# A change to a kernel

A Trainium2 kernel in raw Bass. Each change is traced through the code before it is run; then its result is given, and at the end why.

## The inputs

From the reference program:

~~~python
kernel_name = 'mk_adj_resnorm_d1_adj_512_bc9177'
_drawn_inputs = setup_inputs
def setup_inputs(seed: int = 0):
    np.random.seed(seed)
    _w = jnp.asarray
    def _rec_inputs():
        import jax
        import jax.numpy as jnp
        _gk = jax.random.key(seed)
        x = 7.22e-05 + 1 * jax.random.normal(jax.random.fold_in(_gk, 1), (16, 1024, 512), jnp.float32)
        _w = (1.0 + jnp.arange(1024, dtype=jnp.float32)) ** -0.5
        _w = _w / _w.mean()
        _pij = jnp.clip(0.00390625 * _w[:, None] * _w[None, :], 0.0, 1.0)
        _a = jax.random.uniform(jax.random.fold_in(_gk, 2), (16, 1024, 1024)) < _pij
        adj = _a.astype(jnp.int32)
        return x, adj
    x, adj = _rec_inputs()
    def _L0_gnn_setup():
        import jax, jax.numpy as jnp
        import numpy as np
        EMBED_DIM = 512
        N_HEADS = 8
        HEAD_DIM = EMBED_DIM // N_HEADS
        NEG_INF = -1000000000.0
        key = jax.random.key(seed)
        ks = jax.random.split(key, 10)
        bs, n_agents = (64, 256)
        inputs = jax.random.normal(ks[0], (bs, n_agents, EMBED_DIM), dtype=jnp.float32)
        adj = jax.random.randint(ks[1], (bs, n_agents, n_agents), 0, 2, dtype=jnp.int32)
        s = 1.0 / np.sqrt(EMBED_DIM)
        Wq = jax.random.normal(ks[2], (EMBED_DIM, EMBED_DIM), dtype=jnp.float32) * s
        Wk = jax.random.normal(ks[3], (EMBED_DIM, EMBED_DIM), dtype=jnp.float32) * s
        Wv = jax.random.normal(ks[4], (EMBED_DIM, EMBED_DIM), dtype=jnp.float32) * s
        Wo = jax.random.normal(ks[5], (EMBED_DIM, EMBED_DIM), dtype=jnp.float32) * s
        bq = jnp.zeros((EMBED_DIM,), jnp.float32)
        bk = jnp.zeros((EMBED_DIM,), jnp.float32)
        bv = jnp.zeros((EMBED_DIM,), jnp.float32)
        bo = jnp.zeros((EMBED_DIM,), jnp.float32)
        return {'inputs': inputs, 'adj': adj, 'Wq': Wq, 'bq': bq, 'Wk': Wk, 'bk': bk, 'Wv': Wv, 'bv': bv, 'Wo': Wo, 'bo': bo}
    _L0_gnn_all = _L0_gnn_setup()
    _L0_gnn_in = {k: v for k, v in _L0_gnn_all.items() if k in ('Wq', 'bq', 'Wk', 'bk', 'Wv', 'bv', 'Wo', 'bo', )}
    del _L0_gnn_all
    return {
        "x": x,
        "adj": adj,
        "L0_gnn_Wq": _L0_gnn_in["Wq"],
        "L0_gnn_bq": _L0_gnn_in["bq"],
        "L0_gnn_Wk": _L0_gnn_in["Wk"],
        "L0_gnn_bk": _L0_gnn_in["bk"],
        "L0_gnn_Wv": _L0_gnn_in["Wv"],
        "L0_gnn_bv": _L0_gnn_in["bv"],
        "L0_gnn_Wo": _L0_gnn_in["Wo"],
        "L0_gnn_bo": _L0_gnn_in["bo"],
    }
def setup_inputs(seed=0):
    import zlib
    import numpy as np
    out = dict(_drawn_inputs(seed))
    spreads = {'L0_gnn_bq': (0.0, 0.348),
     'L0_gnn_bk': (0.0, 0.8),
     'L0_gnn_bv': (0.0, 0.1),
     'L0_gnn_bo': (0.0, 0.1)}
    factors = {}
    for name, (base, spread) in spreads.items():
        noise = np.random.default_rng([zlib.crc32(name.encode()), seed]).standard_normal(out[name].shape)
        drawn = base * np.exp(spread * noise) if base else spread * noise
        out[name] = jnp.asarray(drawn.astype(out[name].dtype))
    for name, factor in factors.items():
        out[name] = (out[name] * factor).astype(out[name].dtype)
    return out
~~~

## The kernel

This version passes the check below. Parts that the changes do not touch are left out, as marked.

~~~python
import concourse.bass as bass
from concourse import mybir
from contextlib import ExitStack
F32 = mybir.dt.float32
# ... lines 5 to 10 stand in the diff
BATCH, N, D = 16, 1024, 512
HEADS = 8
HD = D // HEADS
PAIRS = HEADS // 2
KD = D // P
QT = N // P
HALF = 512
BLK = 32
# ... lines 19 to 25 stand in the diff
def until(engine, sem, r, per, count):
    if not isinstance(r, int):
        engine.wait_ge(sem, r * per + count)
    elif r * per + count > 0:
        engine.wait_ge(sem, r * per + count)
def one(b):
    return slice(b, b + 1) if isinstance(b, int) else bass.ds(b, 1)
def project(nc, xt, wq, bq, wk, bk, wv, bv, qk_all, v_all):
    ROUND = 2
    ROUNDS = BATCH // ROUND
    QK_ITEMS, V_ITEMS = 2 * PAIRS, QT // 2
    PER_HALF = QK_ITEMS + V_ITEMS
    ITEMS = 2 * PER_HALF
    BANKS = 8
    QK_RING, V_RING = 4, 2
    with ExitStack() as ctx:
        def sb(name, shape, dt):
            return ctx.enter_context(nc.sbuf_tensor(name, shape, dt))
        def sem(name):
            return ctx.enter_context(nc.semaphore(name))
        w_raw = sb("w_raw", [P, KD, D], F32)
        w_hi = sb("w_hi", [P, 3, KD, D], F32R)
        w_lo = sb("w_lo", [P, 3, KD, D], F32R)
        bias_qk = sb("bias_qk", [P, 2, PAIRS], F32)
        bias_v = sb("bias_v", [P, D], F32)
        x_raw = sb("x_raw", [P, KD, N], F32)
        xt_hi = sb("xt_hi", [P, 2, KD, N], F32R)
        xt_lo = sb("xt_lo", [P, 2, KD, N], F32R)
        out_qk = sb("out_qk", [P, QK_RING, 2, HALF], F32R)
        out_v = sb("out_v", [P, V_RING, D], F32)
# ... lines 56 to 61 stand in the diff
        x_hi_done = sem("x_hi_done")
        x_split = sem("x_split")
# ... lines 64 to 67 left out
        v_out = [sem(f"v_out{n}") for n in range(V_RING)]
        block = ctx.enter_context(nc.Block())
        def kind(n):
            half, m = n // PER_HALF, n % PER_HALF
# ... lines 72 to 85 left out
        def _(sp):
            def load_x(r, par):
                b = r * ROUND + par
                for half in range(2):
                    cols = slice(half * HALF, (half + 1) * HALF)
                    until(sp, x_split, r, 2 * ROUND, 2 * par + half - 1)
                    sp.nop(nofuse=True)
                    sp.dma_start(x_raw[:, :, cols],
                                 xt[one(b), :, cols].rearrange("o (k p) n -> p (o k) n", p=P)
                                 ).then_inc(x_in[half], 16)
            def load_w(n, w):
                if n:
                    sp.wait_ge(w_lo_done, n)
                sp.dma_start(w_raw[:, :, :], w.rearrange("(k p) n -> p k n", p=P)).then_inc(w_in, 16)
            def store(r, par, n):
                b = r * ROUND + par
                half, qk, tile = kind(n)
                until(sp, emptied, r, ROUND * ITEMS, par * ITEMS + n + 1)
                sp.nop(nofuse=True)
                if qk:
                    which, pair = qk
                    ring = qk_count(n) % QK_RING
                    sp.dma_start(qk_all[one(b), pair, :, 2 * which:2 * which + 2, half * HALF:(half + 1) * HALF]
                                 .rearrange("o p w n -> p (o w) n"),
# ... lines 110 to 117 stand in the diff
                    load_x(r, 0)
                    with nc.allow_non_contiguous_dma(reason="512 bias values, once"):
                        for n, v in enumerate((bq, bk)):
                            sp.dma_start(bias_qk[:, n, :], v.rearrange("(g p) -> p g", p=P)).then_inc(bias_in, 16)
                    sp.dma_start(bias_v[:, :], bv.rearrange("(a n) -> a n", a=1).to_broadcast([P, D])
                                 ).then_inc(bias_in, 16)
                    for n, w in enumerate((wq, wk, wv)):
                        load_w(n, w)
                for n in range(ITEMS):
                    if n == 1 and par == 0:
                        load_x(r, 1)
# ... lines 129 to 143 left out
            for n in range(QK_RING):
                sp.wait_ge(qk_out[n], 16 + BATCH * 2 * QK_ITEMS // QK_RING * 16)
            for n in range(V_RING):
                sp.wait_ge(v_out[n], KB * 16 + BATCH * QT // V_RING * KB * 16)
        @block.tensor
        def _(pe):
# ... lines 150 to 156 left out
            def batch(r, par):
                for n in range(ITEMS):
                    half, qk, tile = kind(n)
                    if n % PER_HALF == 0:
                        until(pe, x_split, r, 2 * ROUND, 2 * par + half + 1)
                    if r is 0 and par == 0 and half == 0 and n in (0, PAIRS, QK_ITEMS):
                        pe.wait_ge(w_lo_done, 1 + n // PAIRS)
# ... lines 164 to 173 left out
        def _(act):
            def split_x(r, par, half):
                until(act, x_in[half], r, 16 * ROUND, 16 * (par + 1))
                until(act, filled, r, ROUND * ITEMS, (par - 2) * ITEMS + (half + 1) * PER_HALF)
                cols = slice(half * HALF, (half + 1) * HALF)
                nc.scalar.activation(xt_hi[:, par, :, cols], x_raw[:, :, cols], ACT.Copy).then_inc(x_hi_done, 1)
            def high(r, par, n):
                half, qk, tile = kind(n)
# ... lines 182 to 188 left out
                nc.scalar.activation(out_qk[:, m % QK_RING, 0, :], bank[n % BANKS][:, :], ACT.Identity,
                                     bias=bias_qk[:, which, pair:pair + 1]).then_inc(high_done, 1)
            def batch(r, par, last=False):
                if r is 0 and par == 0:
# ... lines 193 to 202 stand in the diff
                        split_x(r if par == 0 else r + 1, 1 - par, n // PER_HALF)
            for par in range(ROUND):
                batch(0, par)
            with act.Fori(1, ROUNDS - 1) as r:
# ... lines 207 to 209 left out
            batch(ROUNDS - 1, 1, last=True)
        @block.vector
        def _(dve):
            for n in range(QK_RING):
                dve.nop().then_inc(qk_out[n], 16)
            for n in range(V_RING):
                dve.nop().then_inc(v_out[n], KB * 16)
            def split_x(r, par, half):
                until(dve, x_hi_done, r, 2 * ROUND, 2 * par + half + 1)
                cols = slice(half * HALF, (half + 1) * HALF)
                nc.vector.tensor_tensor(xt_lo[:, par, :, cols], x_raw[:, :, cols],
                                        xt_hi[:, par, :, cols].bitcast(F32), ALU.subtract).then_inc(x_split, 1)
            def empty(r, par, n):
                half, qk, tile = kind(n)
                if qk:
# ... lines 225 to 227 left out
                    nc.vector.scalar_tensor_tensor(out=out_qk[:, m % QK_RING, 1, :], in0=bank[n % BANKS][:, :],
                                                   scalar=bias_qk[:, which, pair:pair + 1],
                                                   in1=out_qk[:, m % QK_RING, 0, :].bitcast(F32),
                                                   op0=ALU.add, op1=ALU.subtract).then_inc(emptied, 1)
                else:
                    until(dve, v_out[tile % V_RING], r, KB * 16 * ROUND * QT // V_RING,
                          KB * 16 + KB * 16 * ((par * QT + tile) // V_RING))
                    until(dve, filled, r, ROUND * ITEMS, par * ITEMS + n + 1)
                    nc.vector.tensor_tensor(out_v[:, tile % V_RING, :], bank[n % BANKS][:, :], bias_v[:, :],
                                            ALU.add).then_inc(emptied, 1)
            def batch(r, par, last=False):
                if r is 0 and par == 0:
# ... lines 240 to 250 stand in the diff
                        split_x(r if par == 0 else r + 1, 1 - par, n // PER_HALF)
            for par in range(ROUND):
                batch(0, par)
            with dve.Fori(1, ROUNDS - 1) as r:
                for par in range(ROUND):
                    batch(r, par)
            batch(ROUNDS - 1, 0)
# ... lines 258 to 293 stand in the diff
        def sem(name):
            return ctx.enter_context(nc.semaphore(name))
        wo_hi = sb("wo_hi", [P, PAIRS, D], F32R)
        wo_lo = sb("wo_lo", [P, PAIRS, D], F32R)
        bias_pad = sb("bias_pad", [P, D], F32R)
# ... lines 299 to 316 stand in the diff
        mean_var = sb("mean_var", [P, Z_RING, 2], F32)
        half_power = sb("half_power", [P, 1], F32)
# ... lines 319 to 326 stand in the diff
        wo_in = sem("wo_in")
        bias_in = sem("bias_o_in")
        consts = sem("consts")
# ... lines 330 to 340 stand in the diff
        exped = sem("exped")
        inverted = sem("inverted")
# ... lines 343 to 348 stand in the diff
        projected = sem("projected")
        clipped = sem("clipped")
        summed = sem("summed")
        stat_done = sem("stat_done")
        ready = sem("ready")
        var_done = sem("var_done")
        std_done = sem("std_done")
        finished = sem("finished")
        z_free = [sem(f"z_free{n}") for n in range(Z_RING)]
# ... lines 358 to 423 stand in the diff
        @block.gpsimd
        def _(pool):
            nc.gpsimd.memset(bias_pad[:, :].bitcast(F32), 0.0).then_inc(consts, 1)
# ... lines 427 to 576 stand in the diff
            act.wait_ge(consts, 4)
# ... lines 578 to 655 stand in the diff
        'L0_gnn_Wo', 'L0_gnn_bo']
# ... lines 657 to 673 left out
~~~

## The check

Each version is built for the chip and then run in the instruction-level simulator with its race detector on. The run must end, and the outputs must be finite and agree with the reference within bounds. A version can fail by a data race, a semaphore race, a deadlock, NaN or inf, wrong values, a read of memory that it has not written, or a refusal by the build. The simulator fills memory that was never written with NaN and refuses most reads of bytes that still belong to an earlier tile.

## Change 1, to the kernel above

~~~diff
--- before.py
+++ after.py
@@ -5,6 +5,7 @@
 F32R = mybir.dt.float32r
 BF16 = mybir.dt.bfloat16
 I32 = mybir.dt.int32
+U8 = mybir.dt.uint8
 ALU = mybir.AluOpType
 ACT = mybir.ActivationFunctionType
 P = 128
@@ -19,7 +20,7 @@
 KB = P // BLK
 FJ = N // BLK
 SCALE = HD ** -0.5
-MASKED = -1e30
+SHRINK = -2.0 ** -80
 LN_EPS = 1e-5
 TERMS = ((0, 0), (0, 1), (1, 0))
 QH, QL, KH, KL = 0, 1, 2, 3
@@ -56,6 +57,7 @@
         bank = [ctx.enter_context(nc.psum_tensor(f"bank{n}", [P, HALF], F32)) for n in range(BANKS)]
         w_in = sem("w_in")
         bias_in = sem("bias_in")
+        bias_done = sem("bias_done")
         w_hi_done = sem("w_hi_done")
         w_lo_done = sem("w_lo_done")
         x_in = [sem(f"x_raw_in{n}") for n in range(2)]
@@ -110,8 +112,8 @@
                                  out_qk[:, ring, :, :].bitcast(F32)).then_inc(qk_out[ring], 16)
                 else:
                     for a in range(KB):
-                        sp.dma_start(v_all[one(b), :, :, KB * tile + a, :].rearrange("o g c d -> c (o g) d"),
-                                     out_v[a * BLK:(a + 1) * BLK, tile % V_RING, :].rearrange("c (g d) -> c g d", g=PAIRS)
+                        sp.dma_start(v_all[one(b), :, :, KB * tile + a, :].rearrange("o h c d -> c (o h) d"),
+                                     out_v[a * BLK:(a + 1) * BLK, tile % V_RING, :].rearrange("c (h d) -> c h d", h=HEADS)
                                      ).then_inc(v_out[tile % V_RING], 16)
             def batch(r, par):
                 if isinstance(r, int) and par == 0:
@@ -193,10 +195,14 @@
                     split_x(0, 0, 0)
                     for n in range(3):
                         act.wait_ge(w_in, 16 * (n + 1))
-                        nc.scalar.activation(w_hi[:, n, :, :], w_raw[:, :, :], ACT.Copy).then_inc(w_hi_done, 1)
+                        nc.scalar.activation(w_hi[:, n, :, :], w_raw[:, :, :], ACT.Copy,
+                                             scale=1.0 if n else SHRINK).then_inc(w_hi_done, 1)
                         if n == 0:
                             split_x(0, 0, 1)
                     act.wait_ge(bias_in, 48)
+                    nc.scalar.activation(bias_qk[:, 0, :], bias_qk[:, 0, :], ACT.Copy, scale=SHRINK
+                                         ).then_inc(bias_done, 1)
+                    act.wait_ge(bias_done, 1)
                 for n in range(ITEMS):
                     high(r, par, n)
                     if n % PER_HALF == 3 and not last:
@@ -240,11 +246,12 @@
                     split_x(0, 0, 0)
                     for n in range(3):
                         dve.wait_ge(w_hi_done, n + 1)
-                        nc.vector.tensor_tensor(w_lo[:, n, :, :], w_raw[:, :, :], w_hi[:, n, :, :].bitcast(F32),
-                                                ALU.subtract).then_inc(w_lo_done, 1)
+                        nc.vector.scalar_tensor_tensor(out=w_lo[:, n, :, :], in0=w_raw[:, :, :],
+                                                       scalar=1.0 if n else SHRINK, in1=w_hi[:, n, :, :].bitcast(F32),
+                                                       op0=ALU.mult, op1=ALU.subtract).then_inc(w_lo_done, 1)
                         if n == 0:
                             split_x(0, 0, 1)
-                    dve.wait_ge(bias_in, 48)
+                    dve.wait_ge(bias_done, 1)
                 for n in range(ITEMS):
                     empty(r, par, n)
                     if n % PER_HALF == 3 and not last:
@@ -258,36 +265,42 @@
             batch(ROUNDS - 1, 1, last=True)
 def attend(nc, x, adj, wo, bo, qk_all, v_all, out):
     FIRST, LAST = 0, BATCH - 1
-    HALVES = 2
-    T = 4
-    UNITS = HALVES * PAIRS
+    T = QT // 2
+    UNITS = HEADS
     STEPS = UNITS * T
     TILES = 2 * STEPS
-    CHUNKS = ((0, 11), (11, 22), (22, FJ))
-    NC = len(CHUNKS)
+    PAIRED = FJ // 2
+    CHUNKS = 2
+    CW = PAIRED // CHUNKS
     AHEAD = 2
     RING = 2
     Z_RING = 2
-    TAIL = 26
+    TAIL = 44
     def out_slot(o):
-        return o // T * (STEPS // HALVES) + 23 + T * (o % T)
-    def outs_of(r, t, shift=0):
-        return [o for o in range(-QT if r is not FIRST else 0, QT) if out_slot(o) + shift == t]
-    def masks_of(r, t, shift=0):
-        return [n for n in range(QT + 1 if r is not LAST else QT // HALVES) if T * n + 1 + shift == t]
+        return o // QT * STEPS + 39 + T * (o % QT)
+    def outs_of(b, t, shift=0):
+        return [o for o in range(-2 * QT if b is not FIRST else 0, QT)
+                if out_slot(o) + shift == t and not (isinstance(b, int) and b * QT + o < 0)]
+    def masks_of(b, t, shift=0):
+        if b is LAST:
+            return []
+        begun = not (isinstance(b, int) and b == LAST - 1)
+        return [n for n in range(QT + begun) if T * n + shift == t]
     def rounds(engine, slot):
         for t in range(-AHEAD, STEPS):
-            slot(FIRST, t)
-        with engine.Fori(1, LAST) as r:
-            for t in range(STEPS):
-                slot(r, t)
+            slot(FIRST, 0, t)
+        for t in range(STEPS):
+            slot(FIRST + 1, 1, t)
+        with engine.Fori(1, BATCH // 2 - 1) as r:
+            for p in range(2):
+                for t in range(STEPS):
+                    slot(r * 2 + p, p, t)
+        for t in range(STEPS):
+            slot(LAST - 1, 0, t)
         for t in range(STEPS + TAIL):
-            slot(LAST, t)
-    def there(r, n, per):
-        return not (r is FIRST and n < 0) and not (r is LAST and n >= per)
-    def q_tile(t):
-        t %= STEPS
-        return t // (T * PAIRS) * T + t % T
+            slot(LAST, 1, t)
+    def there(b, n, per):
+        return not (b is FIRST and n < 0) and not (b is LAST and n >= per)
     with ExitStack() as ctx:
         def sb(name, shape, dt):
             return ctx.enter_context(nc.sbuf_tensor(name, shape, dt))
@@ -299,18 +312,19 @@
         ones = sb("ones", [P, P], F32R)
         q_part = sb("q_part", [P, 2, 2, T * P], F32R)
         k_part = sb("k_part", [P, 2, 2, N], F32R)
-        v_block = sb("v_block", [P, FJ, P], F32)
-        adj_in = sb("adj_in", [P, 2, N], I32)
-        mask = sb("mask", [P, QT, N], BF16)
+        v_block = sb("v_block", [P, 2, FJ, HD], F32)
+        adj_in = sb("adj_in", [P, N], I32)
+        mask = sb("mask", [P, 2, QT, N], U8)
         prob = sb("prob", [P, RING, 2, N], F32)
         neg_max = sb("neg_max", [P, RING, 2], F32)
         row_sum = sb("row_sum", [P, RING, 2], F32)
         row_inv = sb("row_inv", [P, RING, 2], F32)
         neg_one = sb("neg_one", [P, 2], F32)
-        prob_t = sb("prob_t", [P, 2, 2, FJ, T, BLK], F32)
-        att = sb("att", [P, HALVES, PAIRS, T * P], F32)
-        att_hi = sb("att_hi", [P, 2, PAIRS, P], F32R)
-        att_lo = sb("att_lo", [P, 2, PAIRS, P], F32R)
+        prob_t = sb("prob_t", [P, 2, FJ, 2, T, BLK], F32)
+        att = sb("att", [P, 2, PAIRS, N], F32)
+        att_odd = sb("att_odd", [P, N], F32)
+        att_hi = sb("att_hi", [P, PAIRS, P], F32R)
+        att_lo = sb("att_lo", [P, PAIRS, P], F32R)
         x_res = sb("x_res", [P, 2, D], F32)
         z = sb("z", [P, Z_RING, D], F32)
         stats = sb("stats", [P, 6], F32)
@@ -319,8 +333,9 @@
         var_eps = sb("var_eps", [P, 1], F32)
         neg_mean = sb("neg_mean", [P, 1], F32)
         inv_std = sb("inv_std", [P, 1], F32)
-        wo_raw = att[:, 0, :, :]
-        bias_raw = att[:, 1, 0, :]
+        wo_raw = att[:, 0, 0:2, :].rearrange("p a (g n) -> p (a g) n", g=2)
+        bias_raw = att[:, 0, 2, 0:D]
+        adj_first = prob_t[:, 1, :, :, :, :].rearrange("p j e t r -> p (j e t r)").bitcast(I32)
         score = [ctx.enter_context(nc.psum_tensor(f"score{n}", [P, N], F32)) for n in range(2)]
         mixed = ctx.enter_context(nc.psum_tensor("mixed", [P, KB, HALF], F32))
         outp = mixed[:, 0, :]
@@ -330,11 +345,12 @@
         wo_hi_done = sem("wo_hi_done")
         wo_lo_done = sem("wo_lo_done")
         qk_in = [sem(f"qk_in{n}") for n in range(2)]
-        v_in = [sem(f"v_in{n}") for n in range(NC)]
-        adj_in_done = [sem(f"adj_in_done{n}") for n in range(2)]
+        v_in = [sem(f"v_in{n}") for n in range(2)]
+        first_in = sem("first_in")
+        first_made = sem("first_made")
+        adj_done = sem("adj_done")
         x_in = [sem(f"x_in{n}") for n in range(2)]
         edges_made = sem("edges_made")
-        first_made = sem("first_made")
         masks_made = sem("masks_made")
         scored = sem("scored")
         masked = sem("masked")
@@ -343,6 +359,7 @@
         normed = [sem("normed_first"), sem("normed_second")]
         turned = sem("turned")
         part_mixed = sem("part_mixed")
+        halves_kept = sem("halves_kept")
         att_kept = sem("att_kept")
         att_hi_done = sem("att_hi_done")
         att_lo_done = sem("att_lo_done")
@@ -358,66 +375,71 @@
         block = ctx.enter_context(nc.Block())
         def rows_of(t, b, q):
             return t[one(b), q * P:(q + 1) * P, :].rearrange("o p n -> p (o n)")
+        def att_part(par, h):
+            return att[h % 2 * HD:(h % 2 + 1) * HD, par, h // 2, :].rearrange("p (t i r) -> p i t r", t=QT, i=KB)
+        def odd_part(h):
+            return att_odd[h % 2 * HD:(h % 2 + 1) * HD, :].rearrange("p (t i r) -> p i t r", t=QT, i=KB)
+        def mixed_part(odd):
+            return mixed[odd * HD:(odd + 1) * HD, :, 0:QT * BLK].rearrange("p i (t r) -> p i t r", t=QT)
+        def att_tile(par, o):
+            return att[:, par ^ (o // QT & 1), :, o % QT * P:(o % QT + 1) * P]
         @block.sync
         def _(sp):
-            def load_qk(r, u):
-                b, half, g = r + u // UNITS, u % UNITS // PAIRS, u % PAIRS
-                until(sp, scored, r, STEPS, (u - 1) * T)
+            def load_qk(b, u, e):
+                h = u % HEADS
+                rows, of = slice(e * HD, (e + 1) * HD), slice(h % 2 * HD, (h % 2 + 1) * HD)
+                until(sp, scored, b, STEPS, (u - 1) * T)
                 sp.nop(nofuse=True)
-                sp.dma_start(q_part[:, u % 2, :, :].bitcast(F32),
-                             qk_all[one(b), g, :, QH:QL + 1, half * T * P:(half + 1) * T * P]
+                sp.dma_start(q_part[rows, u % 2, :, :].bitcast(F32),
+                             qk_all[one(b + u // UNITS), h // 2, of, QH:QL + 1, e * T * P:(e + 1) * T * P]
                              .rearrange("o p w n -> p (o w) n")).then_inc(qk_in[u % 2], 16)
-                sp.dma_start(k_part[:, u % 2, :, :].bitcast(F32),
-                             qk_all[one(b), g, :, KH:KL + 1, :].rearrange("o p w n -> p (o w) n")
+                sp.dma_start(k_part[rows, u % 2, :, :].bitcast(F32),
+                             qk_all[one(b + u // UNITS), h // 2, of, KH:KL + 1, :].rearrange("o p w n -> p (o w) n")
                              ).then_inc(qk_in[u % 2], 16)
-            def load_v(r, u, c):
-                b, g = r + u // UNITS, u % PAIRS
-                lo, hi = CHUNKS[c]
-                until(sp, part_mixed, r, UNITS * NC, (u - 1) * NC + c + 1)
+            def load_v(b, u, quarters):
+                until(sp, part_mixed, b, UNITS * CHUNKS, (u - 1) * CHUNKS)
                 sp.nop(nofuse=True)
-                for i in range(KB):
-                    sp.dma_start(v_block[i * BLK:(i + 1) * BLK, lo:hi, :],
-                                 v_all[one(b), g, :, lo:hi, :].rearrange("o c j d -> c (o j) d")
-                                 ).then_inc(v_in[c], 16)
-            def load_adj(r, n):
-                if r is FIRST and n < T + 2:
-                    if n > 1:
-                        sp.wait_ge(first_made, n - 1)
-                else:
-                    until(sp, masks_made, r, QT, n - 1 - T)
+                for i in quarters:
+                    sp.dma_start(v_block[i * BLK:(i + 1) * BLK, u % 2, :, :],
+                                 v_all[one(b + u // UNITS), u % HEADS, :, :, :].rearrange("o c j d -> c (o j) d")
+                                 ).then_inc(v_in[u % 2], 16)
+            def load_adj(b, n):
+                until(sp, edges_made, b, QT, n)
                 sp.nop(nofuse=True)
-                sp.dma_start(adj_in[:, n % 2, :], rows_of(adj, r + n // QT, n % QT)).then_inc(adj_in_done[n % 2], 16)
-            def load_x(r, o):
-                until(sp, summed, r, QT, o - 1)
+                sp.dma_start(adj_in[:, :], rows_of(adj, b + 1 + n // QT, n % QT)).then_inc(adj_done, 16)
+            def load_x(b, o):
+                until(sp, summed, b, QT, o - 1)
                 sp.nop(nofuse=True)
-                sp.dma_start(x_res[:, o % 2, :], rows_of(x, r + o // QT, o % QT)).then_inc(x_in[o % 2], 16)
-            def store(r, o):
-                until(sp, finished, r, QT, o + 1)
+                sp.dma_start(x_res[:, o % 2, :], rows_of(x, b + o // QT, o % QT)).then_inc(x_in[o % 2], 16)
+            def store(b, o):
+                until(sp, finished, b, QT, o + 1)
                 sp.nop(nofuse=True)
-                sp.dma_start(rows_of(out, r + o // QT, o % QT), z[:, o % Z_RING, :]).then_inc(z_free[o % Z_RING], 16)
-            load_qk(FIRST, 0)
-            sp.dma_start(wo_raw, wo.rearrange("(g p) n -> p g n", p=P)).then_inc(wo_in, 16)
-            sp.dma_start(bias_raw, bo.rearrange("(a n) -> a n", a=1).to_broadcast([P, D])).then_inc(bias_in, 16)
-            for n in range(T):
-                load_adj(FIRST, n)
-            for c in range(NC):
-                load_v(FIRST, 0, c)
-            load_qk(FIRST, 1)
-            def slot(r, t):
-                if (t + 6) % T == 0:
-                    u = (t + 6) // T
-                    if there(r, u, UNITS) and not (r is FIRST and u < 2):
-                        load_qk(r, u)
-                if (t - 1) % T < NC:
-                    u, c = (t - 1) // T, (t - 1) % T
-                    if there(r, u, UNITS) and not (r is FIRST and u < 1):
-                        load_v(r, u, c)
-                for n in masks_of(r, t, -3):
-                    load_adj(r, T + n)
-                for o in outs_of(r, t, -2):
-                    load_x(r, o)
-                for o in outs_of(r, t, 6):
-                    store(r, o)
+                sp.dma_start(rows_of(out, b + o // QT, o % QT), z[:, o % Z_RING, :]).then_inc(z_free[o % Z_RING], 16)
+            for e in range(2):
+                load_qk(FIRST, 0, e)
+            for t in range(T):
+                for n in (t, t + T):
+                    sp.dma_start(adj_first[:, n * N:(n + 1) * N], rows_of(adj, FIRST, n)).then_inc(first_in, 16)
+                if t == 0:
+                    sp.dma_start(wo_raw, wo.rearrange("(g p) n -> p g n", p=P)).then_inc(wo_in, 16)
+                    sp.dma_start(bias_raw, bo.rearrange("(a n) -> a n", a=1).to_broadcast([P, D])).then_inc(bias_in, 16)
+                sp.wait_ge(first_in, (t + 1) * 32)
+            load_v(FIRST, 0, range(KB))
+            for e in range(2):
+                load_qk(FIRST, 1, e)
+            def slot(b, par, t):
+                u, e = (t + 6) // T, (t + 6) % T
+                if e < 2 and there(b, u, UNITS) and not (b is FIRST and u < 2):
+                    load_qk(b, u, e)
+                u, e = (t + 2) // T, (t + 2) % T
+                if e < 2 and there(b, u, UNITS) and not (b is FIRST and u < 1):
+                    load_v(b, u, (2 * e, 2 * e + 1))
+                for n in masks_of(b, t, -2):
+                    load_adj(b, n)
+                for o in outs_of(b, t, -1):
+                    load_x(b, o)
+                for o in outs_of(b, t, 6):
+                    store(b, o)
             rounds(sp, slot)
             for n in range(Z_RING):
                 sp.wait_ge(z_free[n], 16 + BATCH * QT // Z_RING * 16)
@@ -427,150 +449,159 @@
             nc.gpsimd.memset(ones[:, :].bitcast(F32), 1.0).then_inc(consts, 1)
             nc.gpsimd.memset(half_power[:, :], -0.5).then_inc(consts, 1)
             nc.gpsimd.memset(neg_one[:, :], -1.0).then_inc(consts, 1)
-            def make_mask(r, n):
-                until(pool, adj_in_done[n % 2], r, QT // 2 * 16, (T + n) // 2 * 16 + 16)
-                until(pool, masked, r, TILES, TILES // HALVES * (n // T))
+            def make_mask(b, par, n):
+                until(pool, adj_done, b, QT * 16, (n + 1) * 16)
+                until(pool, masked, b, TILES, 0)
                 pool.nop(nofuse=True)
-                m = mask[:, (T + n) % QT, :]
-                nc.gpsimd.tensor_scalar(m, adj_in[:, n % 2, :], 1.0, 0.0, ALU.min, ALU.max).then_inc(edges_made, 1)
-                until(pool, edges_made, r, QT, n + 1)
+                m = mask[:, 1 - par, n, :]
+                nc.gpsimd.tensor_scalar(m, adj_in[:, :], 1.0, 0.0, ALU.min, ALU.max).then_inc(edges_made, 1)
+                until(pool, edges_made, b, QT, n + 1)
                 pool.nop(nofuse=True)
-                nc.gpsimd.tensor_scalar(m, m, -MASKED, MASKED, ALU.mult, ALU.add).then_inc(masks_made, 1)
-            def invert(r, t):
-                until(pool, exped, r, TILES, 2 * (t + 1))
+                nc.gpsimd.tensor_scalar(m, m, -1.0, 1.0, ALU.mult, ALU.add).then_inc(masks_made, 1)
+            def invert(b, t):
+                until(pool, exped, b, TILES, 2 * (t + 1))
                 nc.gpsimd.tensor_tensor(row_inv[:, t % RING, :], row_sum[:, t % RING, :], neg_one[:, :], ALU.pow
                                         ).then_inc(inverted, 1)
-            def normalise(r, t):
-                until(pool, inverted, r, STEPS, t + 1)
+            def normalise(b, t):
+                until(pool, inverted, b, STEPS, t + 1)
                 pool.nop(nofuse=True)
                 part = prob[:, t % RING, 0, :]
                 nc.gpsimd.tensor_scalar(part, part, row_inv[:, t % RING, 0:1], 1.0, ALU.mult, ALU.mult
                                         ).then_inc(normed[0], 1)
-            def split_low(r, o):
-                until(pool, att_hi_done, r, QT, o + 1)
-                q = o % QT
-                nc.gpsimd.tensor_tensor(att_lo[:, o % 2, :, :], att[:, q // T, :, q % T * P:(q % T + 1) * P],
-                                        att_hi[:, o % 2, :, :].bitcast(F32), ALU.subtract).then_inc(att_lo_done, 1)
-            def add_x(r, o):
+            def add_odd(b, par, g):
+                until(pool, halves_kept, b, 2 * UNITS, 4 * (g + 1))
+                part = att[:, par ^ (g // PAIRS & 1), g % PAIRS, :]
+                nc.gpsimd.tensor_tensor(part, part, att_odd[:, :], ALU.add).then_inc(att_kept, 1)
+            def split_low(b, par, o):
+                until(pool, att_hi_done, b, QT, o + 1)
+                nc.gpsimd.tensor_tensor(att_lo[:, :, :], att_tile(par, o), att_hi[:, :, :].bitcast(F32),
+                                        ALU.subtract).then_inc(att_lo_done, 1)
+            def add_x(b, o):
                 zo = z[:, o % Z_RING, :]
-                until(pool, clipped, r, QT, o + 1)
-                until(pool, x_in[o % 2], r, QT // 2 * 16, (o // 2 + 1) * 16)
+                until(pool, clipped, b, QT, o + 1)
+                until(pool, x_in[o % 2], b, QT // 2 * 16, (o // 2 + 1) * 16)
                 pool.nop(nofuse=True)
                 nc.gpsimd.tensor_tensor(zo, zo, x_res[:, o % 2, :], ALU.add).then_inc(summed, 1)
-            def finish(r, o):
+            def finish(b, o):
                 zo = z[:, o % Z_RING, :]
-                until(pool, ready, r, QT, o + 1)
-                until(pool, finished, r, QT, o)
+                until(pool, ready, b, QT, o + 1)
+                until(pool, finished, b, QT, o)
                 pool.nop(nofuse=True)
                 nc.gpsimd.tensor_scalar(var_eps[:, :], mean_var[:, o % Z_RING, 1:2], LN_EPS, None,
                                         ALU.add).then_inc(var_done, 1)
                 nc.gpsimd.tensor_scalar(neg_mean[:, :], mean_var[:, o % Z_RING, 0:1], -1.0, None,
                                         ALU.mult).then_inc(var_done, 1)
-                until(pool, var_done, r, 2 * QT, 2 * (o + 1))
+                until(pool, var_done, b, 2 * QT, 2 * (o + 1))
                 nc.gpsimd.tensor_tensor(inv_std[:, :], var_eps[:, :], half_power[:, :], ALU.pow).then_inc(std_done, 1)
-                until(pool, std_done, r, QT, o + 1)
+                until(pool, std_done, b, QT, o + 1)
                 pool.nop(nofuse=True)
                 nc.gpsimd.tensor_scalar(zo, zo, neg_mean[:, :], inv_std[:, :], ALU.add, ALU.mult
                                         ).then_inc(finished, 1)
             pool.wait_ge(consts, 4)
-            def slot(r, t):
-                if there(r, t + 1, STEPS):
-                    invert(r, t + 1)
-                    normalise(r, t + 1)
-                for o in outs_of(r, t, -1):
-                    split_low(r, o)
-                for o in outs_of(r, t, 1):
-                    add_x(r, o)
-                for o in outs_of(r, t, 4):
-                    finish(r, o)
-                for n in masks_of(r, t):
-                    make_mask(r, n)
+            def slot(b, par, t):
+                if there(b, t + 1, STEPS):
+                    invert(b, t + 1)
+                    normalise(b, t + 1)
+                g = t // (2 * T) - 1
+                if t % (2 * T) == 2 and there(b, g, PAIRS):
+                    add_odd(b, par, g)
+                for o in outs_of(b, t, -2):
+                    split_low(b, par, o)
+                for o in outs_of(b, t, 1):
+                    add_x(b, o)
+                for o in outs_of(b, t, 4):
+                    finish(b, o)
+                for n in masks_of(b, t):
+                    if n < QT:
+                        make_mask(b, par, n)
             rounds(pool, slot)
         @block.tensor
         def _(pe):
-            def scores(r, t):
-                u = t // T
-                if t % T == 0:
-                    until(pe, qk_in[u % 2], r, UNITS // 2 * 32, (u // 2 + 1) * 32)
-                until(pe, masked, r, TILES, 2 * t)
+            def scores(b, t):
+                u, s = t // T, t % T
+                if s == 0:
+                    until(pe, qk_in[u % 2], b, UNITS // 2 * 64, (u // 2 + 1) * 64)
+                until(pe, masked, b, TILES, 2 * t)
                 for half in range(2):
                     cols = slice(half * HALF, (half + 1) * HALF)
-                    for n, (a, b) in enumerate(TERMS):
-                        for head in range(2):
-                            rows = slice(head * HD, (head + 1) * HD)
-                            last = nc.tensor.matmul(score[head][:, cols],
-                                                    q_part[rows, u % 2, a, t % T * P:(t % T + 1) * P],
-                                                    k_part[rows, u % 2, b, cols],
+                    for n, (a, c) in enumerate(TERMS):
+                        for e in range(2):
+                            rows = slice(e * HD, (e + 1) * HD)
+                            last = nc.tensor.matmul(score[e][:, cols],
+                                                    q_part[rows, u % 2, a, s * P:(s + 1) * P],
+                                                    k_part[rows, u % 2, c, cols],
                                                     start=n == 0, stop=n == len(TERMS) - 1)
                 last.then_inc(scored, 1)
-            def mix(r, u, c):
-                until(pe, v_in[c], r, UNITS * KB * 16, (u + 1) * KB * 16)
+            def mix(b, u, c):
                 if c == 0:
-                    until(pe, turned, r, TILES, (u + 1) * 2 * T)
-                    until(pe, att_kept, r, UNITS, u)
-                for j in range(*CHUNKS[c]):
+                    until(pe, v_in[u % 2], b, UNITS // 2 * KB * 16, (u // 2 + 1) * KB * 16)
+                    until(pe, turned, b, TILES, (u + 1) * 2 * T)
+                    until(pe, halves_kept, b, 2 * UNITS, 2 * u)
+                for j in range(c * CW, (c + 1) * CW):
                     for i in range(KB):
                         rows = slice(i * BLK, (i + 1) * BLK)
-                        for head in range(2):
-                            cols = slice(head * HD, (head + 1) * HD)
-                            last = nc.tensor.matmul(mixed[cols, i, 0:T * BLK], v_block[rows, j, cols],
-                                                    prob_t[rows, u % 2, head, j, :, :].rearrange("p t r -> p (t r)"),
-                                                    start=j == 0, stop=j == FJ - 1)
+                        for odd in range(2):
+                            cols = slice(odd * HD, (odd + 1) * HD)
+                            last = nc.tensor.matmul(mixed[cols, i, 0:QT * BLK], v_block[rows, u % 2, 2 * j + odd, :],
+                                                    prob_t[rows, u % 2, 2 * j + odd, :, :, :]
+                                                    .rearrange("p e t r -> p (e t r)"),
+                                                    start=j == 0, stop=j == PAIRED - 1)
                 last.then_inc(part_mixed, 1)
-            def project_out(r, o):
-                if r is FIRST and o == 0:
+            def project_out(b, o):
+                if b is FIRST and o == 0:
                     pe.wait_ge(wo_lo_done, 2)
-                until(pe, att_lo_done, r, QT, o + 1)
-                until(pe, att_kept, r, UNITS, out_slot(o) // T if r is not LAST else min(out_slot(o) // T, UNITS))
-                att_part, w = (att_hi, att_lo), (wo_hi, wo_lo)
+                until(pe, att_lo_done, b, QT, o + 1)
+                until(pe, halves_kept, b, 2 * UNITS, 2 * (out_slot(o) // T if b is not LAST else min(out_slot(o) // T, UNITS)))
+                parts, w = (att_hi, att_lo), (wo_hi, wo_lo)
                 nc.tensor.matmul(outp, ones[:, :], bias_pad[:, :], start=True, stop=False)
                 terms = [(a, c, g) for a, c in TERMS for g in range(PAIRS)]
                 for n, (a, c, g) in enumerate(terms):
-                    last = nc.tensor.matmul(outp, att_part[a][:, o % 2, g, :], w[c][:, g, :],
+                    last = nc.tensor.matmul(outp, parts[a][:, g, :], w[c][:, g, :],
                                             start=False, stop=n == len(terms) - 1)
                 last.then_inc(projected, 1)
-            def slot(r, t):
-                if there(r, t + AHEAD, STEPS):
-                    scores(r, t + AHEAD)
+            def slot(b, par, t):
+                if there(b, t + AHEAD, STEPS):
+                    scores(b, t + AHEAD)
                 u, c = t // T - 1, t % T
-                if c < NC and there(r, u, UNITS):
+                if c < CHUNKS and there(b, u, UNITS):
                     if c == 0:
-                        for o in outs_of(r, t, 1):
-                            until(pe, clipped, r, QT, o + 1)
-                    mix(r, u, c)
-                for o in outs_of(r, t):
-                    project_out(r, o)
+                        for o in outs_of(b, t, 1):
+                            until(pe, clipped, b, QT, o + 1)
+                    mix(b, u, c)
+                for o in outs_of(b, t):
+                    if b is LAST and o > -QT:
+                        until(pe, clipped, b, QT, o)
+                    project_out(b, o)
             rounds(pe, slot)
         @block.scalar
         def _(act):
-            def exponential(r, t, head):
-                until(act, masked, r, TILES, 2 * t + head + 1)
-                part = prob[:, t % RING, head, :]
-                nc.scalar.activation(part, part, ACT.Exp, bias=neg_max[:, t % RING, head:head + 1], scale=-1.0,
-                                     accum_out=row_sum[:, t % RING, head:head + 1]).then_inc(exped, 1)
-            def normalise(r, t):
-                until(act, inverted, r, STEPS, t + 1)
+            def exponential(b, t, e):
+                until(act, masked, b, TILES, 2 * t + e + 1)
+                part = prob[:, t % RING, e, :]
+                nc.scalar.activation(part, part, ACT.Exp, bias=neg_max[:, t % RING, e:e + 1], scale=-1.0,
+                                     accum_out=row_sum[:, t % RING, e:e + 1]).then_inc(exped, 1)
+            def normalise(b, t):
+                until(act, inverted, b, STEPS, t + 1)
                 part = prob[:, t % RING, 1, :]
                 nc.scalar.activation(part, part, ACT.Copy, scale=row_inv[:, t % RING, 1:2]).then_inc(normed[1], 1)
-            def keep_att(r, u):
-                half, g = u % UNITS // PAIRS, u % PAIRS
-                if r is FIRST and u == 0:
+            def keep_halves(b, par, u):
+                if b is FIRST and u == 0:
                     act.wait_ge(wo_lo_done, 2)
-                until(act, part_mixed, r, UNITS * NC, (u + 1) * NC)
-                if g == 0:
-                    until(act, att_lo_done, r, QT, (u // PAIRS - 1) * T)
-                nc.scalar.activation(att[:, half, g, :].rearrange("p (t i r) -> p i t r", t=T, i=KB),
-                                     mixed[:, :, 0:T * BLK].rearrange("p i (t r) -> p i t r", t=T),
-                                     ACT.Copy).then_inc(att_kept, 1)
-            def split_high(r, o):
-                until(act, att_kept, r, UNITS, (o // T + 1) * PAIRS)
-                until(act, projected, r, QT, o - 1)
-                q = o % QT
-                nc.scalar.activation(att_hi[:, o % 2, :, :], att[:, q // T, :, q % T * P:(q % T + 1) * P],
-                                     ACT.Copy).then_inc(att_hi_done, 1)
-            def clip(r, o):
-                until(act, projected, r, QT, o + 1)
-                until(act, z_free[o % Z_RING], r, QT // Z_RING * 16, (o // Z_RING + 1) * 16)
+                until(act, part_mixed, b, UNITS * CHUNKS, (u + 1) * CHUNKS)
+                if u % UNITS == 0:
+                    until(act, att_lo_done, b, QT, (u // UNITS - 1) * QT)
+                if u % 2 == 0:
+                    until(act, att_kept, b, PAIRS, u // 2)
+                nc.scalar.activation(att_part(par ^ (u // UNITS & 1), u % HEADS), mixed_part(0), ACT.Copy
+                                     ).then_inc(halves_kept, 1)
+                nc.scalar.activation(odd_part(u % HEADS), mixed_part(1), ACT.Copy).then_inc(halves_kept, 1)
+            def split_high(b, par, o):
+                until(act, att_kept, b, PAIRS, (o // QT + 1) * PAIRS)
+                until(act, projected, b, QT, o)
+                nc.scalar.activation(att_hi[:, :, :], att_tile(par, o), ACT.Copy).then_inc(att_hi_done, 1)
+            def clip(b, o):
+                until(act, projected, b, QT, o + 1)
+                until(act, z_free[o % Z_RING], b, QT // Z_RING * 16, (o // Z_RING + 1) * 16)
                 nc.scalar.activation(z[:, o % Z_RING, :], outp, ACT.Relu).then_inc(clipped, 1)
             act.wait_ge(wo_in, 16)
             act.wait_ge(bias_in, 16)
@@ -578,78 +609,79 @@
             nc.scalar.activation(wo_hi[:, :, :], wo_raw, ACT.Copy).then_inc(wo_hi_done, 1)
             for p in (0, BLK):
                 nc.scalar.activation(bias_pad[p:p + 1, :], bias_raw[p:p + 1, :], ACT.Copy).then_inc(wo_hi_done, 1)
-            def slot(r, t):
-                if there(r, t + 1, STEPS):
-                    exponential(r, t + 1, 0)
+            def slot(b, par, t):
+                if there(b, t + 1, STEPS):
+                    exponential(b, t + 1, 0)
                 u = t // T - 1
-                if t % T == NC and there(r, u, UNITS):
-                    keep_att(r, u)
-                for o in outs_of(r, t, 1):
-                    clip(r, o)
-                if there(r, t + 1, STEPS):
-                    exponential(r, t + 1, 1)
-                for o in outs_of(r, t, -1):
-                    split_high(r, o)
-                if there(r, t + 1, STEPS):
-                    normalise(r, t + 1)
+                if t % T == 2 and there(b, u, UNITS):
+                    keep_halves(b, par, u)
+                for o in outs_of(b, t, 1):
+                    clip(b, o)
+                if there(b, t + 1, STEPS):
+                    exponential(b, t + 1, 1)
+                for o in outs_of(b, t, -2):
+                    split_high(b, par, o)
+                if there(b, t + 1, STEPS):
+                    normalise(b, t + 1)
             rounds(act, slot)
         @block.vector
         def _(dve):
             for n in range(Z_RING):
                 dve.nop().then_inc(z_free[n], 16)
-            def first_mask(n):
-                dve.wait_ge(adj_in_done[n % 2], (n // 2 + 1) * 16)
-                nc.vector.tensor_scalar(mask[:, n, :], adj_in[:, n % 2, :], 0.0, MASKED,
-                                        ALU.is_le, ALU.mult).then_inc(first_made, 1)
-            def mask_and_max(r, t, head):
-                if head == 0:
-                    if r is FIRST and t < T:
-                        first_mask(t)
-                        dve.wait_ge(first_made, t + 1)
-                    elif t // T % PAIRS == 0:
-                        until(dve, masks_made, r, QT, t // STEPS * QT + q_tile(t) + 1 - T)
-                    until(dve, scored, r, STEPS, t + 1)
-                until(dve, turned, r, TILES, 2 * (t - RING) + head + 1)
+            def first_masks(t):
+                dve.wait_ge(first_in, (t + 1) * 32)
+                for n in (t, t + T):
+                    nc.vector.tensor_scalar(mask[:, 0, n, :], adj_first[:, n * N:(n + 1) * N], 0.0, None,
+                                            ALU.is_le).then_inc(first_made, 1)
+                dve.wait_ge(first_made, 2 * (t + 1))
+            def mask_and_max(b, par, t, e):
+                if e == 0:
+                    if b is FIRST and t < T:
+                        first_masks(t)
+                    elif t % STEPS == 0:
+                        until(dve, masks_made, b, QT, (t // STEPS - 1) * QT + QT)
+                    until(dve, scored, b, STEPS, t + 1)
+                until(dve, turned, b, TILES, 2 * (t - RING) + e + 1)
                 dve.nop(nofuse=True)
-                nc.vector.tensor_tensor_reduce(out=prob[:, t % RING, head, :], in0=score[head][:, :],
-                                               in1=mask[:, q_tile(t), :], scale=-SCALE, scalar=3e38,
-                                               op0=ALU.add, op1=ALU.min,
-                                               accum_out=neg_max[:, t % RING, head:head + 1]).then_inc(masked, 1)
-            def turn(r, t, head):
-                until(dve, normed[head], r, STEPS, t + 1)
+                nc.vector.tensor_tensor_reduce(out=prob[:, t % RING, e, :], in0=score[e][:, :],
+                                               in1=mask[:, par ^ (t // STEPS), t % T + T * e, :],
+                                               scale=-SCALE / SHRINK, scalar=3e38, op0=ALU.add, op1=ALU.min,
+                                               accum_out=neg_max[:, t % RING, e:e + 1]).then_inc(masked, 1)
+            def turn(b, t, e):
+                until(dve, normed[e], b, STEPS, t + 1)
                 u = t // T
-                if t % T == 0 and head == 0:
-                    until(dve, part_mixed, r, UNITS * NC, (u - 1) * NC)
-                nc.vector.transpose(prob_t[:, u % 2, head, :, t % T, :],
-                                    prob[:, t % RING, head, :].rearrange("p (j c) -> p j c", j=FJ)
+                if t % T == 0 and e == 0:
+                    until(dve, part_mixed, b, UNITS * CHUNKS, (u - 1) * CHUNKS)
+                nc.vector.transpose(prob_t[:, u % 2, :, e, t % T, :],
+                                    prob[:, t % RING, e, :].rearrange("p (j c) -> p j c", j=FJ)
                                     ).then_inc(turned, 1)
-            def moments(r, o):
+            def moments(b, o):
                 zo = z[:, o % Z_RING, :]
-                until(dve, summed, r, QT, o + 1)
+                until(dve, summed, b, QT, o + 1)
                 nc.vector.bn_stats(out=stats[:, :], in_=zo).then_inc(stat_done, 1)
-                until(dve, stat_done, r, QT, o + 1)
+                until(dve, stat_done, b, QT, o + 1)
                 dve.nop(nofuse=True)
                 nc.vector.bn_aggr(out=mean_var[:, o % Z_RING, :], in_=stats[:, :]).then_inc(ready, 1)
-            def slot(r, t):
-                for head in range(2):
-                    if there(r, t + 1, STEPS):
-                        mask_and_max(r, t + 1, head)
-                if r is FIRST and t == -1:
+            def slot(b, par, t):
+                for e in range(2):
+                    if there(b, t + 1, STEPS):
+                        mask_and_max(b, par, t + 1, e)
+                if b is FIRST and t == -1:
                     dve.wait_ge(wo_hi_done, 3)
                     nc.vector.tensor_tensor(wo_lo[:, :, :], wo_raw, wo_hi[:, :, :].bitcast(F32),
                                             ALU.subtract).then_inc(wo_lo_done, 1)
                     nc.vector.tensor_tensor(bias_pad[BLK:BLK + 1, :], bias_raw[BLK:BLK + 1, :],
                                             bias_pad[BLK:BLK + 1, :].bitcast(F32), ALU.subtract
                                             ).then_inc(wo_lo_done, 1)
-                for head in range(2):
-                    if t >= 0 and there(r, t, STEPS):
-                        turn(r, t, head)
-                for o in outs_of(r, t, 3):
-                    moments(r, o)
+                for e in range(2):
+                    if t >= 0 and there(b, t, STEPS):
+                        turn(b, t, e)
+                for o in outs_of(b, t, 3):
+                    moments(b, o)
             rounds(dve, slot)
 def build(nc, x, xt, adj, wq, bq, wk, bk, wv, bv, wo, bo, out):
     qk_all = nc.dram_tensor("qk_all", (BATCH, PAIRS, P, 4, N), F32, kind="Internal").ap()
-    v_all = nc.dram_tensor("v_all", (BATCH, PAIRS, BLK, FJ, P), F32, kind="Internal").ap()
+    v_all = nc.dram_tensor("v_all", (BATCH, HEADS, BLK, FJ, HD), F32, kind="Internal").ap()
     project(nc, xt, wq, bq, wk, bk, wv, bv, qk_all, v_all)
     attend(nc, x, adj, wo, bo, qk_all, v_all, out)
 _INS = ['x', 'x_t', 'adj', 'L0_gnn_Wq', 'L0_gnn_bq', 'L0_gnn_Wk', 'L0_gnn_bk', 'L0_gnn_Wv', 'L0_gnn_bv',
~~~

### Trace

1. Hunks in order.
 - Constants: `U8` is new; `MASKED` gives way to `SHRINK = -2.0 ** -80`.
 - `project`: semaphore `bias_done`; V stored per head; `wq` and `bq` scaled by `SHRINK` (`w_hi`, `w_lo`, `bias_qk`).
 - `attend` constants: one head per unit, two tile halves `e` per step, `CHUNKS = 2`, `TAIL = 44`, slots taking `(b, par, t)` with a loop over batch pairs.
 - Buffers: `v_block`, `adj_in`, `mask` (U8), `prob_t`, `att`, `att_odd`, `att_hi`, `att_lo`, and the aliases `wo_raw`, `bias_raw`, `adj_first`.
 - Semaphores: `v_in`, `first_in`, `first_made`, `adj_done`, `halves_kept`.
 - Queues: sync loads; Pool masks and `add_odd`; PE scores and mix; Act `keep_halves`; Vector `first_masks` and maxima. The shape of `v_all` changes.

2. Space, in KiB per partition: wo 8+8, bias_pad 2, ones 0.5, q_part 8, k_part 16, v_block 16, adj_in 4, mask 16, prob 16, prob_t 64, att 32, att_odd 4, att_hi 2, att_lo 2, x_res 4, z 4. The sum is 206.5, or 211456 bytes, plus ten small tensors of 112 bytes (320 if each is padded to 32). That is at most 211776. The Trainium skill (SBUF) gives 224 − 16 = 208 KiB, 212992 bytes. It fits with about 1.2 KB left. PSUM is 2 × 4 KiB plus 8 KiB, which is 16 KiB, unchanged.

3. Sign and magnitude of the mask. The Q weights and bias carry −2^-80, so a score is −2^-80·s. `scale=-SCALE / SHRINK` is +2^77. An edge (mask 0) gives −s/8, and a masked entry gives (1 + about 1e-23)·2^77 = 2^77. The minimum is the negated maximum, and `Exp` with `scale=-1.0` gives exp(s/8 − max), or 0 where masked. A row without edges gives 2^77 everywhere, so exp(0) and a uniform row. The low parts lie near 1e-29 and their products near 1e-28, far above subnormals. No inf arises.

4. Who scales the bias before it is read? Act waits `bias_in` 48, scales `bias_qk[:, 0, :]` in place, increments `bias_done`, and waits for it itself. Vector waits `bias_done`, which follows all three bias DMAs, `bias_v` included. `w_lo` is `w_raw*SHRINK - w_hi`, matching the scaled `w_hi`. Index 0 is `wq` and `bq`. Closed.

5. V layout. The store writes `[32, 8, 64]` from 512 columns split as `(h d)`. The load takes `v_all[b, h]` as `[32, 32, 64]` into each of four quarters, so row c, block j holds key 32j + c. The 32×32 transpose puts prob of query row 32i + r, key 32j + c at partition 32i + c. The matmul contracts the same c. `mixed[odd*64+d, i, (e t r)]` sums the blocks of one parity, and column (e·4 + t)·32 + r is query tile e·4 + t. `att_part` reorders to t·128 + i·32 + r. Even plus odd is the full sum.

6. PSUM in the mix. Row tile i writes bank i only. The two parities write partitions 0–63 and 64–127, different quadrants, so each `start=j == 0` clears only its own bits, as the Trainium skill (PSUM) states. The width of 256 fp32 fits a bank. Score row tiles e write different two-bank tensors.

7. Loads of q, k and v. Per unit there are four q/k DMAs, 64 counts; PE waits `(u // 2 + 1) * 64` with 256 per batch. Unit u is issued after `scored` ≥ (u−1)·4, so unit u−2 has been read and its semaphore wait met. `v_in` also gets 64 per unit, and reuse waits `part_mixed` ≥ 2(u−1). At t=30, u=8 loads unit 0 of b+1. At LAST, `there` stops it.

8. First masks. `adj_first` is 8192 ints in `prob_t[:, 1]`. Sync waits (t+1)·32 before the next pair of DMAs, so no count mixes. Vector reads pairs (t, t+4) for t=0..3 before `mask_and_max`. Is the area overwritten early? The first `turn` into slot 1 is t=4, later on Vector and after the `first_made` wait for 8. Closed.

9. Later masks. Pool in batch b makes `mask[:, 1 - par]` at t=4n, after `masked` ≥ 64b, so batch b−1's reads are over. Loads stand at t=4n−2, wait `edges_made` ≥ 8b+n, and adj_in is thus free. n=8 at t=30 loads tile 0 of b+2; at b=13 that is batch 15, and b=14 has no n=8. Vector at t=32 waits `masks_made` 8b+8 and reads `par ^ 1`. The U8 values are 0 and 1 only, so −1·m+1 stays in range.

10. Att reuse. Unit 0 of batch b waits `att_lo_done` ≥ 8(b−1), so all tiles of b−2 in that parity slot have been split. Tile 7 of b−2 is o=−9, split at t=1; unit 0 is kept at t=6. `att_odd` is rewritten at even u after `att_kept` ≥ 4b + u/2; `add_odd` for g waits `halves_kept` 16b + 4(g+1) and runs at t=2, 10, 18, 26 (g=−1 to 2). For LAST, g=3 comes at t=34. `wo_raw` and `bias_raw` lie in `att[:, 0]`, and the first keep waits `wo_lo_done` 2.

11. Bank 0 shared by `outp` and the mix. Project at t=7 waits `halves_kept` 16b+2, so unit 0 is out; the mix at t=8 waits `clipped` for that o. At t=0 the shift finds o=−10, which is the projection at t=31 of the batch before. At b=1, o=−9 and −10 give negative tiles and are filtered. In the tail o=−1 sits at slot 35, after unit 7 is kept at 34; later ones wait `clipped` ≥ 8b+o. The last is o=7 at 67, stored at 73, within 76 slots.

12. Single-buffered `att_hi` and `att_lo`: `split_high` waits `projected` ≥ 8b+o, every earlier projection, and `split_low` waits `att_hi_done` o+1. Ordered.

13. Could the queues lock? At t=7/8: PE issues scores(9) before project(7); Act slot 8 needs `masked` of step 9, which needs scores(9). Clip then needs project(7), which needs Act's keep in slot 6 and Pool's split in slot 5. Pool slot 10 inverts step 11 before waiting for the keep of unit 1, which Act does after exponential(11, 0) and before exponential(11, 1). But `invert` waits both exponentials, and Act's keep waits only for PE slots 8 and 9. No cycle. Sync's waits reach back only to earlier slots.

14. Operand legality. `keep_halves` moves partitions 64–127 to 0–63 or the reverse on ScalarE, starts 0 or 64; the Trainium skill does not say this is barred for an activation. Pool touches SBUF only. U8 as the second input beside one PSUM input keeps the one-PSUM-input rule. The pair loop gives b = 2..13, with 14 at parity 0 and 15 at parity 1.

15. No fault was found. The riskiest access is the mix into bank 0 after a projection, closed by `until(pe, clipped, b, QT, o + 1)` with `halves_kept`. What remains open is the narrow space margin and the partition shift. The forecast is a pass.

Verdict before the run: it passes the check (chance of passing: 85 in 100).

### Result

The version passed the check. It also gave the right result on a Trainium2 chip.

## Why change 1 passed

A near version failed with a data race:

~~~text
RaceCondition: Serialization hazard (Pool instruction with Q7 core 4 reading SBUF partitions 64-79 then Pool instruction with Q7 core 0 reading SBUF partitions 64-79): the earlier instruction is Pool instruction #40 and engine Pool is only synchronized with Pool instructions through #39 when the current instruction issues; two Q7 cores both reading, or both writing, the same 16 SBUF partitions at the same time can corrupt data and hang the Pool engine (seen on trn2 hardware). Make the Pool engine wait for the earlier instruction's completion before it issues the current one.
Earlier instruction:
[cut]
~~~

From that version to this one:

~~~diff
--- before.py
+++ after.py
@@ -469,10 +469,8 @@
                 nc.gpsimd.tensor_scalar(part, part, row_inv[:, t % RING, 0:1], 1.0, ALU.mult, ALU.mult
                                         ).then_inc(normed[0], 1)
-            def add_odd(b, par, u):
-                h = u % HEADS
-                until(pool, halves_kept, b, 2 * UNITS, 2 * (u + 1))
-                rows = slice(h % 2 * HD, (h % 2 + 1) * HD)
-                part = att[rows, par ^ (u // UNITS & 1), h // 2, :]
-                nc.gpsimd.tensor_tensor(part, part, att_odd[rows, :], ALU.add).then_inc(att_kept, 1)
+            def add_odd(b, par, g):
+                until(pool, halves_kept, b, 2 * UNITS, 4 * (g + 1))
+                part = att[:, par ^ (g // PAIRS & 1), g % PAIRS, :]
+                nc.gpsimd.tensor_tensor(part, part, att_odd[:, :], ALU.add).then_inc(att_kept, 1)
             def split_low(b, par, o):
                 until(pool, att_hi_done, b, QT, o + 1)
@@ -505,7 +503,7 @@
                     invert(b, t + 1)
                     normalise(b, t + 1)
-                u = t // T - 1
-                if t % T == 2 and there(b, u, UNITS):
-                    add_odd(b, par, u)
+                g = t // (2 * T) - 1
+                if t % (2 * T) == 2 and there(b, g, PAIRS):
+                    add_odd(b, par, g)
                 for o in outs_of(b, t, -2):
                     split_low(b, par, o)
@@ -593,10 +591,11 @@
                 if u % UNITS == 0:
                     until(act, att_lo_done, b, QT, (u // UNITS - 1) * QT)
-                until(act, att_kept, b, UNITS, u - 1)
+                if u % 2 == 0:
+                    until(act, att_kept, b, PAIRS, u // 2)
                 nc.scalar.activation(att_part(par ^ (u // UNITS & 1), u % HEADS), mixed_part(0), ACT.Copy
                                      ).then_inc(halves_kept, 1)
                 nc.scalar.activation(odd_part(u % HEADS), mixed_part(1), ACT.Copy).then_inc(halves_kept, 1)
             def split_high(b, par, o):
-                until(act, att_kept, b, UNITS, (o // QT + 1) * UNITS)
+                until(act, att_kept, b, PAIRS, (o // QT + 1) * PAIRS)
                 until(act, projected, b, QT, o)
                 nc.scalar.activation(att_hi[:, :, :], att_tile(par, o), ACT.Copy).then_inc(att_hi_done, 1)
~~~

The most fragile place is Pool's addition of the odd-block half. It sits among Pool instructions that cover all partitions, and nothing makes it wait for the `normalise` issued just before it. The passing form takes `part = att[:, par ^ (g // PAIRS & 1), g % PAIRS, :]` and `att_odd[:, :]`: all 128 partitions, start 0, so each Q7 core keeps the partitions it has in `normalise` and `split_low`.

The near version added one head at a time on `rows = slice(h % 2 * HD, (h % 2 + 1) * HD)`. For odd h the operand starts at partition 64, and cores are counted from there, so core 0 serves 64–79. In a full-height instruction core 4 serves them. The message names that pair: core 4, then core 0, reading partitions 64–79, with Pool synchronized only through #39 and the earlier instruction being #40. The earlier one is likely a full-height Pool instruction such as `normalise`; its text is cut.

The wait on `halves_kept` orders Act's copies before the addition but does not cover the preceding Pool instruction. Pairing the heads needs the new counts: four halves per pair, so `4 * (g + 1)` by the end of pair g, and Act's `if u % 2 == 0:` wait on `att_kept` before `att_odd` is refilled.

The trace in hindsight. The forecast was right, but no step examined the partition start of Pool operands, where the near version failed; step 14 says only "Pool touches SBUF only". Step 10 comes nearest, with the `halves_kept` and `att_kept` counts that the pairing needs. Its schedule for `add_odd` is true: g=−1 at t=2 is the previous batch's pair 3, so the counts hold. The recounted space, 206.5 KiB or 211456 bytes, stands. The result settles the doubts on space and on ScalarE's partition shift.

To carry over. When a Pool instruction is narrowed to a partition range that does not start where its Pool neighbours start, check for a wait on the neighbour's completion, since different Q7 cores then serve the same 16 partitions.
